# A change to a kernel

A Trainium2 kernel in raw Bass. Each change is traced through the code before it is run; then its result is given, and at the end why.

## The inputs

The reference program's inputs, by name, type and shape:

~~~text
x: float32 [16, 256, 512]
ctx_2048: float32 [16, 256, 512]
mask_BxS2_bf1: bool [16, 256]
L0_xattn_theta_w: float32 [128, 256]
L0_xattn_theta_b: float32 [128]
L0_xattn_phi_w: float32 [128, 256]
L0_xattn_phi_b: float32 [128]
L0_xattn_g_w: float32 [128, 256]
L0_xattn_g_b: float32 [128]
L0_xattn_w_w: float32 [256, 128]
L0_xattn_w_b: float32 [256]
L0_xattn_bn_gamma: float32 [256]
L0_xattn_bn_beta: float32 [256]
L0_xattn_bn_mean: float32 [256]
L0_xattn_bn_var: float32 [256]
L1_xattn_Wq: float32 [512, 512]
L1_xattn_Wk: float32 [512, 512]
L1_xattn_Wv: float32 [512, 512]
L1_xattn_Wo: float32 [512, 512]
L1_xattn_ln_gamma: float32 [512]
L1_xattn_ln_beta: float32 [512]
L1_xattn_gate: float32 [1]
~~~

## The kernel

This version passes the check below. Parts that the changes do not touch are left out, as marked.

~~~python
from contextlib import ExitStack
import concourse.bass as bass
from concourse import mybir
F32 = mybir.dt.float32
F32R = mybir.dt.float32r
U8 = mybir.dt.uint8
ALU = mybir.AluOpType
ACT = mybir.ActivationFunctionType
AX = mybir.AxisListType
P = 128
LN_EPS = 1e-5
BN_EPS = 1e-5
def two_layer_cross_attention(
    nc, x, ctx2, mask, wpgT, thT, ww, cols, pgb, wkT, wqT, wvT, woT, mask_bias, out,
):
    B, C, N = x.shape
    CI = thT.shape[1]
    H = 16
    DH = N // H
    KC = C // P
    KN = N // P
    G = H // 4
    RQ = 3 * DH
    R_MASK, R_M = RQ, RQ + 1
    R_ALL = RQ + 3
    SCALE = float(DH) ** -0.5
    assert C == 256 and N == 512 and CI == P and DH == 32
    V_THB, V_GAM, V_BET, V_MEAN, V_VAR, V_WB, V_LG, V_LB, V_GATE = 0, 1, 3, 5, 7, 9, 11, 15, 19
    NV = 20
    with ExitStack() as ctx:
        def sb(name, shape, dt=F32):
            return ctx.enter_context(nc.sbuf_tensor(name, shape, dt))
# ... lines 33 to 35 left out
        def sem(name, each_sample):
            s = ctx.enter_context(nc.semaphore(name))
            per[name] = each_sample
            return (s, name)
        def after(eng, s, sample, k):
            value = per[s[1]] * sample + k
            if isinstance(value, int) and value <= 0:
                return
            eng.wait_ge(s[0], value)
        def after_plain(eng, s, sample, k):
            if not isinstance(sample, int):
                eng.wait_ge(vec_in[0], 48)
            after(eng, s, sample, k)
        wpg = sb("wpg", [P, 2, KC, 2 * CI], F32R)
        thw = sb("thw", [P, 2, KC, CI], F32R)
        wwT = sb("wwT", [P, 2, C], F32R)
        wk = sb("wk", [P, 2, KN, N], F32R)
        wq = sb("wq", [P, 2, KN, N], F32R)
        wv = sb("wv", [P, 2, KN, N], F32R)
        wo = sb("wo", [P, 2, KN, N], F32R)
        vec = sb("vec", [P, NV])
        bias_pg = sb("bias_pg", [P, 2 * CI])
        ident = sb("ident", [P, P])
        ones = sb("ones", [P, DH])
        neg_half = sb("neg_half", [P, 2])
        bn_scale = sb("bn_scale", [P, KC])
        bn_shift = sb("bn_shift", [P, KC])
        bn_tmp = sb("bn_tmp", [P, KC])
        gate_t = sb("gate_t", [P, 1])
        mask8 = sb("mask8", [B, C], U8)
# ... lines 66 to 72 stand in the diff
        gp = sb("gp", [P, 2 * KC * N], F32R)
        ks = sb("ks", [P, 2, G, C], F32R)
        m32 = sb("m32", [P, 2, P])
        ms = sb("ms", [P, 2, P], F32R)
        as_ = sb("as_", [P, 2, C], F32R)
        ths = sb("ths", [P, 2, N], F32R)
        x1 = sb("x1", [P, KC, N])
        res = sb("res", [P, KC, N])
        a32 = sb("a32", [P, KN, C])
        kst = sb("kst", [P, H, C], F32R)
        qst = sb("qst", [P, H, C], F32R)
# ... lines 84 to 89 stand in the diff
        st6 = sb("st6", [P, KC, 6])
        mv = sb("mv", [P, KC, 2])
# ... lines 92 to 98 stand in the diff
        ck = cs[:, :, :].rearrange("p a (k n) -> p a k n", k=KC)
        gpv = gp[:, :].rearrange("p (m w a c) -> p m w a c", m=KN, w=2, a=2)
        qs = gp[:, :].rearrange("p (a g t) -> p a g t", a=2, g=G)
        m_bank_t = lambda b_: b_[:, :].rearrange("p (a c) -> p a c", a=2)
        ST = [bank("ST0"), bank("ST1")]
        PV = bank("PV")
        CB = [bank("C0"), bank("C1")]
# ... lines 106 to 112 stand in the diff
        setup_v = sem("setup_v", 0)
        setup_bn = sem("setup_bn", 0)
        setup_g = sem("setup_g", 0)
# ... lines 116 to 121 stand in the diff
        wwT_full = sem("wwT_full", 0)
        wwT_done = sem("wwT_done", 0)
        bias_stored = sem("bias_stored", 0)
        x_in, c_in = sem("x_in", 16), sem("c_in", 16)
        half_in = [sem(f"half{i}_in", 2 * 5 * 16) for i in range(2)]
        k_moved = [sem(f"k_moved{i}", 4) for i in range(2)]
        q_moved = [sem(f"q_moved{i}", 4) for i in range(2)]
        maskrow_in, mrow_in, stored = sem("maskrow_in", 16), sem("mrow_in", 32), sem("stored", 16)
        pg_full, th_full, aT_full = sem("pg_full", 2), sem("th_full", 1), sem("aT_full", 2)
        M_full, A_full, wy_full, x1T_full = sem("M_full", 1), sem("A_full", 1), sem("wy_full", 2), sem("x1T_full", 2)
        K_full, Q_full, V_full = sem("K_full", 2), sem("Q_full", 2), sem("V_full", 2)
        pre_full, mT_full = sem("pre_full", H), sem("mT_full", 1)
        ST_full, PV_full, O_full = sem("ST_full", H), sem("PV_full", G), sem("O_full", 2)
        pg32_done, pgH_done, pgL_done = sem("pg32_done", 2), sem("pgH_done", 2), sem("pgL_done", 2)
        thH_done, thL_done = sem("thH_done", 1), sem("thL_done", 1)
        a32_done, aH_done, aL_done = sem("a32_done", 4), sem("aH_done", 2), sem("aL_done", 2)
        m32_done, MH_done, ML_done = sem("m32_done", 2), sem("MH_done", 1), sem("ML_done", 1)
        AH_done, AL_done = sem("AH_done", 1), sem("AL_done", 1)
        x1_done, x1TH_done, x1TL_done = sem("x1_done", 2), sem("x1TH_done", 2), sem("x1TL_done", 2)
        KH_done, KL_done = sem("KH_done", 2), sem("KL_done", 2)
# ... lines 142 to 147 stand in the diff
        st6_done, mv_done, ve_done, rstd_done, xhat_done = (
            sem("st6_done", 2), sem("mv_done", 5), sem("ve_done", 1), sem("rstd_done", 1), sem("xhat_done", 2))
        mean_done = sem("mean_done", 1)
        xH_done, xL_done = sem("xH_done", 1), sem("xL_done", 1)
        cH_done, cL_done = sem("cH_done", 1), sem("cL_done", 1)
        small = pg32[:, :, :].rearrange("p a b -> p (a b)")
        s_wpg = small[:, 0:512].rearrange("p (k n) -> p k n", k=KC)
        s_th = small[:, 512:768].rearrange("p (k n) -> p k n", k=KC)
        s_ww = small[:, 768:1024].rearrange("p (k n) -> p k n", k=KC)
        stage = [pt[:, 4 * i:4 * i + 4, :] for i in range(2)]
        big = [(wk, wkT), (wq, wqT), (wv, wvT), (wo, woT)]
        STN = [8 * (k // 8) + 2 * (k % 4) + (k % 8) // 4 for k in range(H)]
        block = ctx.enter_context(nc.Block())
# ... lines 161 to 169 stand in the diff
                after_plain(sp, xL_done, s, 0)
                sp.dma_start(xin[:, :, :], x[s].rearrange("(k p) n -> p k n", p=P)).then_inc(x_in[0], 16)
            def low_rows(s, half, dst, low, row, done):
                after_plain(sp, done, s, half + 1)
                d = dst[:, :, :].rearrange("p (f j g) t -> p f j g t", f=2, j=4)
                for j in range(4):
                    sp.dma_start(d[row:row + DH, half, j, :, :].bitcast(F32),
                                 low[DH * j:DH * j + DH, 2 * half:2 * half + 2, :].bitcast(F32)
                                 ).then_inc(half_in[half][0], 16)
            def high_again(s, half, dst, row, moved):
                after_plain(sp, moved[half], s, 4)
                sp.dma_start(dst[row:row + DH, 8 * half:8 * half + 8, :].bitcast(F32),
                             dst[0:DH, 8 * half:8 * half + 8, :].bitcast(F32)).then_inc(half_in[half][0], 16)
            def stack_k(s, half):
                after_plain(sp, ST_full, s, 8 * half - 8)
                low_rows(s, half, kst, ks[:, 1, :, :], 2 * DH, KL_done)
                high_again(s, half, kst, DH, k_moved)
# ... lines 187 to 213 stand in the diff
                    stack_k(nb, 1)
                    if isinstance(nb, int) and nb == 0:
                        sp.wait_ge(stack_set[0], 2)
                    sp.dma_start(kst[R_MASK:R_MASK + 1, :, :].bitcast(F32),
                                 mask_bias[nb].rearrange("(o n) -> o n", o=1).unsqueeze(1).to_broadcast([1, H, C])
                                 ).then_inc(maskrow_in[0], 16)
                    stack_q(nb, 1)
                    for a, s in enumerate((mH_done, mL_done)):
                        after_plain(sp, s, nb, 1)
                        sp.dma_start(qst[R_M + a:R_M + a + 1, :, :].bitcast(F32), mrow[:, a, :].bitcast(F32)).then_inc(mrow_in[0], 16)
                if cb is not None:
                    after_plain(sp, out_done, cb, 2)
                    sp.dma_start(out[cb].rearrange("(k p) n -> p k n", p=P), res[:, :, :]).then_inc(stored[0], 16)
            turn(None, 0, 1)
            turn(0, 1, 2)
            with sp.Fori(1, B - 2) as i:
# ... lines 230 to 232 left out
            after_plain(sp, stored, B, 0)
        @block.gpsimd
        def _(pool):
            pool.memset(ident[:, :], 0.0).then_inc(ident_set[0], 1)
            pool.memset(ones[:, :], 1.0).then_inc(const_done[0], 1)
            pool.memset(neg_half[:, :], -0.5).then_inc(const_done[0], 1)
            pool.wait_ge(ident_set[0], 1)
            pool.affine_select(out=ident[:, :], in_=ident[:, :], compare_op=ALU.not_equal, fill=1.0,
                               base=0, pattern=[[-1, P]], channel_multiplier=1).then_inc(const_done[0], 1)
            def make_rstd(s):
                after(pool, ve_done, s, 1)
                pool.tensor_tensor(rstd[:, :], var_eps[:, :], neg_half[:, :], ALU.pow).then_inc(rstd_done[0], 1)
            def x_low(s):
                after(pool, xH_done, s, 1)
                pool.tensor_tensor(xs[:, 1, :], xin[:, :, :].rearrange("p k n -> p (k n)"),
                                   xs[:, 0, :].bitcast(F32), ALU.subtract).then_inc(xL_done[0], 1)
            def c_low(s):
                after(pool, cH_done, s, 1)
                pool.tensor_tensor(cs[:, 1, :], cin[:, :, :].rearrange("p k n -> p (k n)"),
                                   cs[:, 0, :].bitcast(F32), ALU.subtract).then_inc(cL_done[0], 1)
            pool.wait_ge(const_done[0], 3)
# ... lines 254 to 272 stand in the diff
                        src = pg32[:, 2 * i:2 * i + 2, :].rearrange("p m (w c) -> p m w c", w=2)
# ... lines 274 to 289 stand in the diff
                turn(i, i + 1, i + 2)
            turn(B - 2, B - 1, None)
            turn(B - 1, None, None)
        @block.scalar
        def _(act):
            def x_high(s):
                after(act, x_in, s, 16)
                after(act, Q_full, s, 0)
                act.activation(xs[:, 0, :], xin[:, :, :].rearrange("p k n -> p (k n)"), ACT.Copy).then_inc(xH_done[0], 1)
            def c_high(s):
# ... lines 300 to 328 stand in the diff
                    after(act, stored, cb, 0)
                    after(act, x1_done, cb, 2)
                    act.activation(res[:, :, :], x1[:, :, :], ACT.Copy).then_inc(res_done[0], 1)
                def a_high(i):
                    after(act, a32_done, nb, 2 * i + 2)
                    after(act, pg_full, nb, 2)
                    act.activation(aT[:, 0, 2 * i:2 * i + 2, :], a32[:, 2 * i:2 * i + 2, :], ACT.Copy
# ... lines 336 to 340 left out
                def high(full, bank_, dst, i, done, free, free_k):
                    after(act, free, nb, free_k)
                    after(act, full, nb, i + 1)
                    act.activation(dst[:, 0, 2 * i:2 * i + 2, :], bank_[:, :].rearrange("p (a t) -> p a t", a=2),
                                   ACT.Copy).then_inc(done[0], 1)
                k_high = lambda i: high(K_full, DB[i], ks, i, KH_done, pre_full, 0)
                q_high = lambda i: high(Q_full, DB[i], qs, i, QH_done, M_full, 1)
                x1T_high = lambda i: high(x1T_full, CB[i], x1T, i, x1TH_done, th_full, 1)
                def move(dst, src, half, j, done, moved):
# ... lines 350 to 352 left out
                    act.activation(dst[0:DH, n:n + 2, :], src[DH * j:DH * j + DH, 0, 2 * half:2 * half + 2, :].bitcast(F32),
                                   ACT.Copy).then_inc(moved[half][0], 1)
                k_move = lambda half, j: move(kst, ks, half, j, KH_done, k_moved)
                q_move = lambda half, j: move(qst, qs, half, j, QH_done, q_moved)
                def values(i):
                    if cb is not None:
                        after(act, PV_full, cb, 4)
                    after(act, V_full, nb, i + 1)
                    act.activation(vt[:, i, :], CB[i][:, :], ACT.Copy).then_inc(V_done[0], 1)
                S1, S2 = nb is not None, cb is not None
                if S1:
# ... lines 364 to 369 stand in the diff
                    k_high(0)
                if S2:
                    keep_x1()
                for k in range(4, 8):
                    exp(k)
                if S1:
# ... lines 376 to 399 stand in the diff
                    for j in range(4):
                        q_move(1, j)
# ... lines 402 to 410 stand in the diff
                turn(i, i + 1, i + 2)
            turn(B - 2, B - 1, None)
            turn(B - 1, None, None)
        @block.vector
        def _(dve):
            def stats(s):
                after(dve, c_in, s, 16)
                for k in range(KC):
                    dve.bn_stats(st6[:, k, :], cin[:, k, :]).then_inc(st6_done[0], 1)
                after(dve, st6_done, s, KC)
                dve.tensor_tensor(mv[:, :, 0], st6[:, :, 1], st6[:, :, 4], ALU.add).then_inc(mv_done[0], 1)
                dve.tensor_tensor(mv[:, :, 1], st6[:, :, 1], st6[:, :, 4], ALU.subtract).then_inc(mv_done[0], 1)
                dve.tensor_tensor(ve[:, :], st6[:, :, 2], st6[:, :, 5], ALU.add).then_inc(mv_done[0], 1)
                after(dve, mv_done, s, 3)
                dve.tensor_scalar(mean[:, :], mv[:, :, 0], 0.5, None, ALU.mult).then_inc(mean_done[0], 1)
                dve.tensor_scalar(ve2[:, :], ve[:, :], 1.0 / N, LN_EPS, ALU.mult, ALU.add).then_inc(mv_done[0], 1)
                dve.scalar_tensor_tensor(out=dsq[:, :], in0=mv[:, :, 1], scalar=0.25, in1=mv[:, :, 1],
# ... lines 428 to 452 stand in the diff
                              ALU.subtract).then_inc(setup_bn[0], 1)
            dve.wait_ge(setup_bn[0], 3)
            dve.tensor_tensor(bn_tmp[:, :], bn_shift[:, :], bn_scale[:, :], ALU.mult).then_inc(setup_bn[0], 1)
            for k in range(KC):
                dve.tensor_scalar(s_ww[:, k, :], s_ww[:, k, :], bn_scale[:, k:k + 1], None,
                                  ALU.mult).then_inc(ww_scaled[0], 1)
            dve.wait_ge(setup_bn[0], 4)
            dve.tensor_tensor(bn_shift[:, :], bn_tmp[:, :], vec[:, V_BET:V_BET + KC], ALU.add).then_inc(setup_bn[0], 1)
# ... lines 461 to 466 stand in the diff
            dve.tensor_tensor(wwT[:, 1, :], EB[:, 0:C], wwT[:, 0, :].bitcast(F32), ALU.subtract).then_inc(wwT_done[0], 1)
            dve.wait_ge(gate_done[0], 1)
            def turn(cb, nb, pb):
                def low(done_h, bank_, dst, hi, i, s, done):
                    after(dve, done_h, s, i + 1)
                    dve.tensor_tensor(dst, bank_[:, :].rearrange("p (a t) -> p a t", a=2), hi.bitcast(F32),
                                      ALU.subtract).then_inc(done[0], 1)
                def attended(g):
                    if cb is None:
# ... lines 476 to 482 stand in the diff
                    after(dve, rec_done, cb, g + 1)
                    dve.tensor_tensor(o32[:, g, :], PV[:, 0:C], rec[:, :], ALU.mult).then_inc(o32_done[0], 1)
                    if g % 2:
                        i = g // 2
                        after(dve, O_full, cb, 0)
                        after(dve, o32_done, cb, g + 1)
                        dve.tensor_copy(os_[:, 0, g - 1:g + 1, :], o32[:, g - 1:g + 1, :]).then_inc(oH_done[0], 1)
                if nb is not None:
                    after(dve, pgL_done, nb, 0)
                    for i in range(2):
                        after(dve, pg_full, nb, i + 1)
                        dve.tensor_tensor(pg32[:, 2 * i:2 * i + 2, :], CB[i][:, :].rearrange("p (m n) -> p m n", m=2),
                                          bias_pg[:, :].unsqueeze(1).to_broadcast([P, 2, 2 * CI]), ALU.add
# ... lines 496 to 500 left out
                    for i in range(2):
                        after(dve, aH_done, nb, i + 1)
                        dve.tensor_tensor(aT[:, 1, 2 * i:2 * i + 2, :], a32[:, 2 * i:2 * i + 2, :],
                                          aT[:, 0, 2 * i:2 * i + 2, :].bitcast(F32), ALU.subtract).then_inc(aL_done[0], 1)
                    after(dve, thH_done, nb, 1)
                    dve.scalar_tensor_tensor(out=ths[:, 1, :], in0=EB[:, :], scalar=vec[:, V_THB:V_THB + 1],
                                             in1=ths[:, 0, :].bitcast(F32), op0=ALU.add,
                                             op1=ALU.subtract).then_inc(thL_done[0], 1)
                    after(dve, M_full, nb, 1)
                    dve.tensor_scalar(m32[:, 0, :], EB[:, 0:P], 1.0 / N, None, ALU.mult).then_inc(m32_done[0], 1)
                    after(dve, m32_done, nb, 1)
                    dve.scalar_tensor_tensor(out=m32[:, 1, :], in0=EB[:, P:2 * P], scalar=1.0 / N, in1=m32[:, 0, :],
                                             op0=ALU.mult, op1=ALU.add).then_inc(m32_done[0], 1)
# ... lines 514 to 516 left out
                    dve.tensor_tensor(ms[:, 1, :], m32[:, 1, :], ms[:, 0, :].bitcast(F32),
                                      ALU.subtract).then_inc(ML_done[0], 1)
                    after(dve, A_full, nb, 1)
                    dve.tensor_copy(as_[:, 0, :], EB[:, 0:C]).then_inc(AH_done[0], 1)
                    after(dve, AH_done, nb, 1)
                    dve.tensor_tensor(as_[:, 1, :], EB[:, 0:C], as_[:, 0, :].bitcast(F32),
                                      ALU.subtract).then_inc(AL_done[0], 1)
                k_low = lambda i: low(KH_done, DB[i], ks[:, 1, 2 * i:2 * i + 2, :], ks[:, 0, 2 * i:2 * i + 2, :],
                                      i, nb, KL_done)
                q_low = lambda i: low(QH_done, DB[i], qs[:, 1, 2 * i:2 * i + 2, :], qs[:, 0, 2 * i:2 * i + 2, :],
# ... lines 527 to 529 left out
                def sum_x1():
                    if cb is not None:
                        after(dve, res_done, cb, 1)
                    for i in range(KC):
                        after(dve, wy_full, nb, i + 1)
                        dve.scalar_tensor_tensor(out=x1[:, i, :], in0=CB[i][:, :], scalar=bn_shift[:, i:i + 1],
                                                 in1=xin[:, i, :], op0=ALU.add, op1=ALU.add).then_inc(x1_done[0], 1)
                def maximum(n):
                    after(dve, pre_full, nb, n + 1)
                    dve.tensor_reduce(mx[:, :, n], DB[n % 2][:, :].rearrange("p (a s) -> p a s", a=2),
                                      AX.X, ALU.max).then_inc(max_done[0], 1)
                def final(i):
                    after(dve, O_full, cb, i + 1)
                    after(dve, res_done, cb, 1)
                    dve.scalar_tensor_tensor(out=res[:, i, :], in0=CB[i][:, :], scalar=gate_t[:, 0:1],
                                             in1=res[:, i, :], op0=ALU.mult, op1=ALU.add).then_inc(out_done[0], 1)
                S1, S2 = nb is not None, cb is not None
                if S1:
# ... lines 548 to 550 left out
                if S1:
# ... lines 552 to 557 left out
                if S1:
                    q_low(0)
                if S2:
                    attended(2)
                if S1:
                    q_low(1)
                if S2:
                    attended(3)
                if pb is not None:
                    stats(pb)
# ... lines 568 to 583 stand in the diff
                    maximum(15)
                    after(dve, mT_full, nb, 1)
                    dve.tensor_copy(mrow[:, 0, :], EB[0:H, 0:C]).then_inc(mH_done[0], 1)
                    after(dve, mH_done, nb, 1)
                    dve.tensor_tensor(mrow[:, 1, :], EB[0:H, 0:C], mrow[:, 0, :].bitcast(F32),
                                      ALU.subtract).then_inc(mL_done[0], 1)
            turn(None, 0, 1)
            turn(0, 1, 2)
            with dve.Fori(1, B - 2) as i:
                turn(i, i + 1, i + 2)
            turn(B - 2, B - 1, None)
# ... lines 595 to 616 stand in the diff
                last = None
                for n, (k, a, b) in enumerate(jobs):
                    if only is None or n in only:
                        last = pe.matmul(dst, left(a, k), right(b, k), start=(n == 0), stop=(n == len(jobs) - 1))
                return last
            def turn(cb, nb, pb):
                def phi_g():
                    after(pe, cH_done, nb, 1)
                    after(pe, cL_done, nb, 1)
                    after(pe, V_done, nb, 0)
                    for m in range(KN):
                        if cb is not None and m % 2 == 0:
                            after(pe, out_done, cb, 0) if m else after(pe, out_done, cb, -1)
                        last = product(CB[m // 2][:, (m % 2) * 256:(m % 2) * 256 + 256], KC,
                                       lambda a, k: ck[:, a, k, m * P:(m + 1) * P], lambda b, k: wpg[:, b, k, :])
                        if m % 2:
                            last.then_inc(pg_full[0], 1)
                def theta():
                    after(pe, xH_done, nb, 1)
                    after(pe, xL_done, nb, 1)
                    after(pe, mL_done, nb, 0)
                    if isinstance(nb, int) and nb == 0:
                        pe.wait_ge(wwT_done[0], 2)
                    product(EB[:, :], KC, lambda a, k: thw[:, a, k, :], lambda b, k: xk[:, b, k, :]
                            ).then_inc(th_full[0], 1)
                def m_product():
                    after(pe, pgL_done, nb, 2)
                    after(pe, thL_done, nb, 1)
                    for m in range(KN):
                        for a in range(2):
                            last = pe.matmul(EB[:, 0:2 * P], gpv[:, m, 1, a, :],
                                             gpv[:, m, 0, :, :].rearrange("p a c -> p (a c)"),
                                             start=(m == 0 and a == 0), stop=(m == KN - 1 and a == 1))
                    last.then_inc(M_full[0], 1)
                def a_product():
                    after(pe, ML_done, nb, 1)
                    product(EB[:, 0:C], 1, lambda a, k: ms[:, a, :], lambda b, k: wwT[:, b, :]).then_inc(A_full[0], 1)
                def w_y():
                    after(pe, AL_done, nb, 1)
                    for i in range(KC):
                        product(CB[i][:, :], 1, lambda a, k: as_[:, a, i * P:(i + 1) * P],
                                lambda b, k: ths[:, b, :]).then_inc(wy_full[0], 1)
                def x1_transposed():
                    after(pe, x1_done, nb, 2)
                    for d in range(KN):
                        for s in range(KC):
                            last = pe.transpose(CB[d // 2][:, (d % 2) * C + s * P:(d % 2) * C + (s + 1) * P],
                                                x1[:, s, d * P:(d + 1) * P], ident[:, :])
                        if d % 2:
# ... lines 666 to 672 stand in the diff
                    if g % 2:
# ... lines 674 to 680 stand in the diff
                    last = product(DB[g // 2][:, (g % 2) * C:(g % 2) * C + C], KN,
                                   lambda a, k: wq[:, a, k, g * P:(g + 1) * P], lambda b, k: x1T[:, b, k, :])
                    if g % 2:
                        last.then_inc(Q_full[0], 1)
                def scores(n):
                    if n == 0:
                        after(pe, maskrow_in, nb, 16)
                        pe.wait_ge(stack_set[0], 2) if isinstance(nb, int) and nb == 0 else None
# ... lines 689 to 692 left out
                    else:
                        after(pe, max_done, nb, n - 1)
                    for t in range(2):
                        last = pe.matmul(DB[n % 2][:, t * C:(t + 1) * C], qst[0:R_MASK + 1, n, t * P:(t + 1) * P],
                                         kst[0:R_MASK + 1, n, :], start=True, stop=True)
                    last.then_inc(pre_full[0], 1)
                def scores_t(k):
                    if cb is None:
# ... lines 701 to 703 left out
                    after(pe, exp_done, cb, max(k - 1, 0))
                    n = STN[k]
                    for s in range(2):
                        last = pe.matmul(ST[k % 2][:, s * C:(s + 1) * C], kst[0:R_ALL, n, s * P:(s + 1) * P],
                                         qst[0:R_ALL, n, :], start=True, stop=True)
                    last.then_inc(ST_full[0], 1)
                def attend(g):
                    if cb is None:
                        return
                    if g == 0:
# ... lines 714 to 727 stand in the diff
                        i, w = divmod(q, 12)
                        last = product(CB[i][:, :], KN, lambda a, k: aT[:, a, k, i * P:(i + 1) * P],
                                       lambda b, k: wv[:, b, k, :], only=(w,))
                        if w == 11:
                            last.then_inc(V_full[0], 1)
                def o_matmuls(lo, hi):
# ... lines 734 to 739 stand in the diff
                        last = product(CB[i][:, :], KN, lambda a, k: os_[:, a, k, i * P:(i + 1) * P],
                                       lambda b, k: wo[:, b, k, :], only=(w,))
                        if w == 11:
                            last.then_inc(O_full[0], 1)
                S1, S2 = nb is not None, cb is not None
                beside = {k: [] for k in range(-1, H)}
                if S1:
# ... lines 747 to 757 left out
                    beside[14] = [lambda: q_tile(3)]
                if S2:
                    for g in range(G - 1):
                        beside[4 * g + 5].insert(0, lambda g=g: attend(g))
                for k in range(-1, H):
                    if k >= 0:
                        scores_t(k)
# ... lines 765 to 771 stand in the diff
                for n in range(H):
                    if S1:
                        if n < 8:
                            v_matmuls(3 + 21 * n // 8, 3 + 21 * (n + 1) // 8)
                        scores(n)
                    if S2 and n >= 8:
                        o_matmuls(24 * (n - 8) // 7 if n < 15 else 24, min(24, 24 * (n - 7) // 7))
                if pb is not None:
                    a_transposed(pb)
                if S1:
                    after(pe, max_done, nb, H)
                    for t in range(2):
# ... lines 784 to 790 stand in the diff
            turn(B - 2, B - 1, None)
            turn(B - 1, None, None)
def kernel(**inputs):
    import numpy as np
    import concourse.bacc as bacc
    from concourse.bass_utils import run_bass_kernel_spmd
# ... lines 797 to 803 left out
    arrays = {
# ... lines 805 to 808 left out
        "thT": a["L0_xattn_theta_w"].T,
        "ww": a["L0_xattn_w_w"],
# ... lines 811 to 821 left out
    B, C, N = a["x"].shape
    args.append(nc.dram_tensor("mask_bias", (B, C), F32, kind="Internal").ap())
    args.append(nc.dram_tensor("out", (B, C, N), F32, kind="ExternalOutput").ap())
# ... lines 825 to 827 left out
~~~

## The check

Each version is built for the chip and then run in the instruction-level simulator with its race detector on. The run must end, and the outputs must be finite and agree with the reference within bounds. A version can fail by a data race, a semaphore race, a deadlock, NaN or inf, wrong values, a read of memory that it has not written, or a refusal by the build. The simulator fills memory that was never written with NaN and refuses most reads of bytes that still belong to an earlier tile. The race detector takes semaphore waits and drains, with what follows from them, as order. Queue order serves between TensorE's matmuls and transposes, except in the row-tile case below; on another engine it does not order a compute instruction's write after an earlier compute instruction's read, whatever the distance. It also counts as data races, when nothing orders them, two engines on one PSUM bank and 32-partition quadrant, reads included; two matmuls from different row tiles of one tiling mode into one bank and quadrant; and two Pool instructions in which different Q7 cores both read or both write the same 16 partitions, the cores being counted from each operand's start partition. A wait on an engine's compute instruction covers its earlier compute instructions. Most reads of SBUF or PSUM bytes last written under another tensor's name are refused, padding included.

## Change 1, to the kernel above

~~~diff
--- before.py
+++ after.py
@@ -66,7 +66,6 @@
         mask_row = sb("mask_row", [B, C], F32R)
         xin = sb("xin", [P, KC, N])
         cin = sb("cin", [P, KC, N])
-        xhat = sb("xhat", [P, KC, N])
         xs = sb("xs", [P, 2, KC * N], F32R)
         cs = sb("cs", [P, 2, KC * N], F32R)
         pg32 = sb("pg32", [P, KN, 2 * CI])
@@ -84,6 +83,7 @@
         vt = sb("vt", [P, KC, N])
         pt = sb("pt", [P, 8, 2 * C])
         rec = sb("rec", [P, C])
+        pts = sb("pts", [P, 4, C])
         os_ = sb("os_", [P, 2, G, C], F32R)
         mx = sb("mx", [P, 2, H])
         mrow = sb("mrow", [H, 2, C], F32R)
@@ -92,7 +92,7 @@
         ve, ve2, dsq, mean = (sb(n, [P, KC]) for n in ("ve", "ve2", "dsq", "mean"))
         var_eps = sb("var_eps", [P, KC])
         rstd = sb("rstd", [P, KC])
-        o32 = xhat[:, :, :].rearrange("p k n -> p (k n)").rearrange("p (g t) -> p g t", g=G)
+        o32 = a32
         x1T = xs[:, :, :].rearrange("p a (k t) -> p a k t", k=KN)
         aT = cs[:, :, :].rearrange("p a (k t) -> p a k t", k=KN)
         xk = xs[:, :, :].rearrange("p a (k n) -> p a k n", k=KC)
@@ -106,7 +106,7 @@
         DB = [bank("D0"), bank("D1")]
         EB = bank("E")
         vec_in = sem("vec_in", 0)
-        stage_in = [sem(f"stage_in{i}", 0) for i in range(5)]
+        stage_in = [sem(f"stage_in{i}", 0) for i in range(6)]
         const_done = sem("const_done", 0)
         stack_set = sem("stack_set", 0)
         ident_set = sem("ident_set", 0)
@@ -116,6 +116,7 @@
         gate_done = sem("gate_done", 0)
         w_high = sem("w_high", 0)
         w_low = sem("w_low", 0)
+        wk_low = sem("wk_low", 0)
         small_high = sem("small_high", 0)
         small_low = sem("small_low", 0)
         ww_scaled = sem("ww_scaled", 0)
@@ -142,6 +143,7 @@
         QH_done, QL_done = sem("QH_done", 2), sem("QL_done", 2)
         V_done = sem("V_done", 2)
         max_done, mH_done, mL_done = sem("max_done", H), sem("mH_done", 1), sem("mL_done", 1)
+        pts_done = sem("pts_done", H)
         exp_done, rec_done, o32_done = sem("exp_done", H), sem("rec_done", G), sem("o32_done", G)
         oH_done, oL_done, out_done = sem("oH_done", 2), sem("oL_done", 2), sem("out_done", 2)
         res_done = sem("res_done", 1)
@@ -161,9 +163,7 @@
         @block.sync
         def _(sp):
             def load_c(s):
-                after_plain(sp, xhat_done, s, 0)
-                after_plain(sp, cH_done, s, 0)
-                after_plain(sp, cL_done, s, 0)
+                after_plain(sp, aT_full, s, 0)
                 sp.dma_start(cin[:, :, :], ctx2[s].rearrange("(k p) n -> p k n", p=P)).then_inc(c_in[0], 16)
             def load_x(s):
                 after_plain(sp, x1_done, s, 0)
@@ -187,27 +187,33 @@
             def stack_q(s, half):
                 low_rows(s, half, qst, qs[:, 1, :, :], DH, QL_done)
                 high_again(s, half, qst, 2 * DH, q_moved)
+            def load_weight(n):
+                if n >= 2:
+                    sp.wait_ge(w_high[0], n - 1)
+                    sp.wait_ge((wk_low if n == 2 else w_low)[0], 1)
+                sp.dma_start(stage[n % 2], big[n][1].rearrange("(k p) n -> p k n", p=P)).then_inc(stage_in[n][0], 16)
+            load_c(0)
             sp.dma_start(small[:, 0:512], wpgT.rearrange("(k p) n -> p k n", p=P)).then_inc(stage_in[4][0], 16)
-            sp.dma_start(s_th, thT.rearrange("(k p) n -> p k n", p=P)).then_inc(stage_in[4][0], 16)
-            sp.dma_start(s_ww, ww.rearrange("(k p) n -> p k n", p=P)).then_inc(stage_in[4][0], 16)
-            load_c(0)
             load_x(0)
             sp.dma_start(vec[:, :], cols).then_inc(vec_in[0], 16)
+            sp.dma_start(s_th, thT.rearrange("(k p) n -> p k n", p=P)).then_inc(stage_in[5][0], 16)
+            sp.dma_start(s_ww, ww.rearrange("(k p) n -> p k n", p=P)).then_inc(stage_in[5][0], 16)
             sp.dma_start(bias_pg[:, :], pgb).then_inc(vec_in[0], 16)
+            load_weight(0)
+            load_weight(1)
             sp.dma_start(mask8[:, :], mask).then_inc(vec_in[0], 16)
-            for i in range(4):
-                if i >= 2:
-                    sp.wait_ge(w_high[0], i - 1)
-                    sp.wait_ge(w_low[0], i - 1)
-                sp.dma_start(stage[i % 2], big[i][1].rearrange("(k p) n -> p k n", p=P)).then_inc(stage_in[i][0], 16)
             sp.wait_ge(setup_v[0], 1)
             sp.dma_start(mask_bias, mask_row[:, :].bitcast(F32)).then_inc(bias_stored[0], 16)
+            load_weight(2)
+            load_c(1)
             sp.wait_ge(bias_stored[0], 16)
             def turn(cb, nb, pb):
-                if pb is not None:
+                if pb is not None and cb is not None:
                     load_c(pb)
                 if nb is not None:
                     stack_k(nb, 0)
+                    if cb is None:
+                        load_weight(3)
                     if pb is not None:
                         load_x(pb)
                     stack_q(nb, 0)
@@ -254,19 +260,23 @@
             make_rstd(0)
             pool.wait_ge(setup_bn[0], 1)
             pool.tensor_tensor(bn_tmp[:, :], bn_scale[:, :], neg_half[:, :], ALU.pow).then_inc(setup_g[0], 1)
-            c_low(0)
             x_low(0)
-            pool.wait_ge(xL_done[0], 1)
-            pool.memset(kst[RQ:P, :, :].bitcast(F32), -1.0).then_inc(stack_set[0], 1)
-            pool.wait_ge(stack_set[0], 1)
-            pool.memset(qst[RQ:P, :, :].bitcast(F32), 1.0).then_inc(stack_set[0], 1)
-            pool.wait_ge(stack_set[0], 2)
-            for n in range(4):
+            def set_rows(stack, value):
+                pool.memset(stack[RQ:P, :, :].bitcast(F32), value).then_inc(stack_set[0], 1)
+                pool.wait_ge(stack_set[0], 1 if stack is kst else 2)
+            def cut_low(n):
                 pool.wait_ge(w_high[0], n + 1)
                 w = big[n][0]
                 pool.tensor_tensor(w[:, 1, :, :], stage[n % 2], w[:, 0, :, :].bitcast(F32),
                                    ALU.subtract).then_inc(w_low[0], 1)
+            pool.wait_ge(xL_done[0], 1)
+            set_rows(kst, -1.0)
             def turn(cb, nb, pb):
+                def out_low(i):
+                    after(pool, oH_done, cb, i + 1)
+                    pool.tensor_tensor(os_[:, 1, 2 * i:2 * i + 2, :], o32[:, 2 * i:2 * i + 2, :],
+                                       os_[:, 0, 2 * i:2 * i + 2, :].bitcast(F32),
+                                       ALU.subtract).then_inc(oL_done[0], 1)
                 if nb is not None:
                     for i in range(2):
                         after(pool, pgH_done, nb, i + 1)
@@ -274,16 +284,26 @@
                         pool.tensor_tensor(gpv[:, 2 * i:2 * i + 2, :, 1, :], src,
                                            gpv[:, 2 * i:2 * i + 2, :, 0, :].bitcast(F32),
                                            ALU.subtract).then_inc(pgL_done[0], 1)
-                if cb is not None:
-                    for i in range(2):
-                        after(pool, oH_done, cb, i + 1)
-                        pool.tensor_tensor(os_[:, 1, 2 * i:2 * i + 2, :], o32[:, 2 * i:2 * i + 2, :],
-                                           os_[:, 0, 2 * i:2 * i + 2, :].bitcast(F32),
-                                           ALU.subtract).then_inc(oL_done[0], 1)
+                if cb is None:
+                    for n in range(1, 3):
+                        cut_low(n)
+                    pool.wait_ge(w_low[0], 2)
+                    set_rows(qst, 1.0)
+                    cut_low(3)
+                else:
+                    for k in range(H):
+                        after(pool, exp_done, cb, k + 1)
+                        if k % 4 == 0:
+                            after(pool, PV_full, cb, k // 4)
+                        pool.tensor_tensor(pts[:, k % 4, :], pt[:, k % 8, 0:C], pt[:, k % 8, C:2 * C],
+                                           ALU.add).then_inc(pts_done[0], 1)
+                        if k == 11:
+                            out_low(0)
+                    out_low(1)
                 if pb is not None:
                     make_rstd(pb)
+                    c_low(pb)
                     x_low(pb)
-                    c_low(pb)
             turn(None, 0, 1)
             turn(0, 1, 2)
             with pool.Fori(1, B - 2) as i:
@@ -300,29 +320,32 @@
                 after(act, c_in, s, 16)
                 after(act, V_full, s, 0)
                 act.activation(cs[:, 0, :], cin[:, :, :].rearrange("p k n -> p (k n)"), ACT.Copy).then_inc(cH_done[0], 1)
-            def a_transposed_out(s):
+            def a_transposed_out(s, cb):
                 after(act, aL_done, s, 0)
+                if cb is not None:
+                    after(act, oL_done, cb, 2)
                 for d in range(KN):
                     after(act, aT_full, s, d // 2 + 1)
                     act.activation(a32[:, d, :], DB[d // 2][:, (d % 2) * C:(d % 2) * C + C], ACT.Identity,
                                    bias=vec[:, V_LB + d:V_LB + d + 1],
                                    scale=vec[:, V_LG + d:V_LG + d + 1]).then_inc(a32_done[0], 1)
+            def cut_high(n):
+                act.wait_ge(stage_in[n][0], 16)
+                act.activation(big[n][0][:, 0, :, :], stage[n % 2], ACT.Copy).then_inc(w_high[0], 1)
             c_high(0)
             x_high(0)
             act.wait_ge(vec_in[0], 48)
-            a_transposed_out(0)
+            cut_high(0)
+            a_transposed_out(0, None)
             act.activation(gate_t[:, :], vec[:, V_GATE:V_GATE + 1], ACT.Tanh).then_inc(gate_done[0], 1)
-            for n in range(4):
-                act.wait_ge(stage_in[n][0], 16)
-                act.activation(big[n][0][:, 0, :, :], stage[n % 2], ACT.Copy).then_inc(w_high[0], 1)
             def turn(cb, nb, pb):
                 def exp(k):
                     if cb is None:
                         return
                     if k % 4 == 0:
                         after(act, PV_full, cb, max(k // 4 - 1, 0))
-                    if k == 0 and isinstance(cb, int) is False:
-                        act.wait_ge(w_low[0], 4)
+                    if k == 0 and isinstance(cb, int) and cb == 0:
+                        act.wait_ge(w_low[0], 3)
                     after(act, ST_full, cb, k + 1)
                     act.activation(pt[:, k % 8, :], ST[k % 2][:, :], ACT.Exp, scale=SCALE).then_inc(exp_done[0], 1)
                 def keep_x1():
@@ -364,6 +387,8 @@
                     a_high(0)
                     a_high(1)
                     theta_high()
+                    if cb is None:
+                        cut_high(1)
                 for k in range(4):
                     exp(k)
                 if S1:
@@ -376,24 +401,24 @@
                     k_high(1)
                     x1T_high(0)
                     x1T_high(1)
+                    if cb is None:
+                        cut_high(2)
                 for k in range(8, 12):
                     exp(k)
                     if S1:
                         k_move(0, k - 8)
                 if S1:
                     q_high(0)
+                    q_move(0, 0)
+                    q_move(0, 1)
                 exp(12)
                 if S1:
-                    q_move(0, 0)
+                    q_move(0, 2)
+                    q_move(0, 3)
                 exp(13)
-                if S1:
-                    q_move(0, 1)
                 exp(14)
-                if S1:
-                    q_move(0, 2)
                 exp(15)
                 if S1:
-                    q_move(0, 3)
                     q_high(1)
                     for j in range(4):
                         k_move(1, j)
@@ -402,9 +427,11 @@
                     values(0)
                     values(1)
                 if pb is not None:
+                    if cb is None:
+                        cut_high(3)
+                    c_high(pb)
                     x_high(pb)
-                    c_high(pb)
-                    a_transposed_out(pb)
+                    a_transposed_out(pb, cb)
             turn(None, 0, 1)
             turn(0, 1, 2)
             with act.Fori(1, B - 2) as i:
@@ -428,25 +455,29 @@
                                          op0=ALU.mult, op1=ALU.mult).then_inc(mv_done[0], 1)
                 after(dve, mv_done, s, 5)
                 dve.tensor_tensor(var_eps[:, :], ve2[:, :], dsq[:, :], ALU.add).then_inc(ve_done[0], 1)
-            def normalise(s, o_sample):
-                after(dve, aT_full, s, 0)
-                if o_sample is not None:
-                    after(dve, oL_done, o_sample, 2)
+            def normalise(s):
+                after(dve, cH_done, s, 1)
+                after(dve, cL_done, s, 1)
                 after(dve, rstd_done, s, 1)
                 after(dve, mean_done, s, 1)
                 for k in range(KC):
-                    dve.tensor_scalar(xhat[:, k, :], cin[:, k, :], mean[:, k:k + 1], rstd[:, k:k + 1],
+                    dve.tensor_scalar(cin[:, k, :], cin[:, k, :], mean[:, k:k + 1], rstd[:, k:k + 1],
                                       ALU.subtract, ALU.mult).then_inc(xhat_done[0], 1)
             stats(0)
+            dve.wait_ge(stage_in[4][0], 16)
+            dve.tensor_copy(wpg[:, 0, :, :], s_wpg).then_inc(small_high[0], 1)
+            dve.wait_ge(small_high[0], 1)
+            dve.tensor_tensor(wpg[:, 1, :, :], s_wpg, wpg[:, 0, :, :].bitcast(F32), ALU.subtract).then_inc(small_low[0], 1)
+            after(dve, cH_done, 0, 1)
+            dve.tensor_tensor(cs[:, 1, :], cin[:, :, :].rearrange("p k n -> p (k n)"),
+                              cs[:, 0, :].bitcast(F32), ALU.subtract).then_inc(cL_done[0], 1)
             dve.wait_ge(vec_in[0], 48)
             dve.tensor_scalar(bn_scale[:, :], vec[:, V_VAR:V_VAR + KC], BN_EPS, None, ALU.add).then_inc(setup_bn[0], 1)
-            dve.wait_ge(stage_in[4][0], 48)
-            dve.tensor_copy(wpg[:, 0, :, :], s_wpg).then_inc(small_high[0], 1)
+            dve.wait_ge(stage_in[5][0], 32)
             dve.tensor_copy(thw[:, 0, :, :], s_th).then_inc(small_high[0], 1)
             dve.wait_ge(small_high[0], 2)
-            dve.tensor_tensor(wpg[:, 1, :, :], s_wpg, wpg[:, 0, :, :].bitcast(F32), ALU.subtract).then_inc(small_low[0], 1)
             dve.tensor_tensor(thw[:, 1, :, :], s_th, thw[:, 0, :, :].bitcast(F32), ALU.subtract).then_inc(small_low[0], 1)
-            normalise(0, None)
+            normalise(0)
             dve.wait_ge(setup_g[0], 1)
             dve.tensor_tensor(bn_scale[:, :], bn_tmp[:, :], vec[:, V_GAM:V_GAM + KC], ALU.mult).then_inc(setup_bn[0], 1)
             dve.tensor_tensor(bn_shift[:, :], vec[:, V_WB:V_WB + KC], vec[:, V_MEAN:V_MEAN + KC],
@@ -461,6 +492,8 @@
             dve.tensor_scalar(rec[0:B, :], mask8[:, :], 1.0, 3e38, ALU.subtract, ALU.mult).then_inc(setup_bn[0], 1)
             dve.wait_ge(setup_bn[0], 6)
             dve.tensor_scalar(mask_row[:, :], rec[0:B, :], 1e3, None, ALU.mult).then_inc(setup_v[0], 1)
+            dve.wait_ge(w_high[0], 1)
+            dve.tensor_tensor(wk[:, 1, :, :], stage[0], wk[:, 0, :, :].bitcast(F32), ALU.subtract).then_inc(wk_low[0], 1)
             dve.wait_ge(wwT_full[0], 1)
             dve.tensor_copy(wwT[:, 0, :], EB[:, 0:C]).then_inc(wwT_done[0], 1)
             dve.wait_ge(wwT_done[0], 1)
@@ -476,7 +509,7 @@
                         return
                     if g == 0:
                         if nb is not None:
-                            after(dve, aT_full, nb, 2)
+                            after(dve, aL_done, nb, 2)
                         after(dve, oL_done, cb, 0)
                     after(dve, PV_full, cb, g + 1)
                     dve.reciprocal(rec[:, :], PV[:, C:2 * C]).then_inc(rec_done[0], 1)
@@ -568,16 +601,18 @@
                 if S1:
                     for n in range(8):
                         maximum(n)
-                if pb is not None:
-                    normalise(pb, cb)
                 if S1:
                     for n in range(8, 12):
                         maximum(n)
                 if S2:
                     final(0)
                 if S1:
-                    for n in range(12, 15):
-                        maximum(n)
+                    maximum(12)
+                    maximum(13)
+                if pb is not None:
+                    normalise(pb)
+                if S1:
+                    maximum(14)
                 if S2:
                     final(1)
                 if S1:
@@ -595,22 +630,23 @@
             turn(B - 1, None, None)
         @block.tensor
         def _(pe):
+            def a_transposed(s_):
+                after(pe, xhat_done, s_, 2)
+                for d in range(KN):
+                    if d % 2 == 0:
+                        after(pe, max_done, s_, d // 2 - 1)
+                    for s in range(KC):
+                        last = pe.transpose(DB[d // 2][:, (d % 2) * C + s * P:(d % 2) * C + (s + 1) * P],
+                                            cin[:, s, d * P:(d + 1) * P], ident[:, :])
+                    if d % 2:
+                        last.then_inc(aT_full[0], 1)
             pe.wait_ge(const_done[0], 3)
+            a_transposed(0)
             pe.wait_ge(ww_scaled[0], 2)
             for k in range(KC):
                 last = pe.transpose(EB[:, k * P:(k + 1) * P], s_ww[:, k, :], ident[:, :])
             last.then_inc(wwT_full[0], 1)
             pe.wait_ge(small_low[0], 2)
-            def a_transposed(s_):
-                after(pe, xhat_done, s_, 2)
-                after(pe, max_done, s_, 0)
-                for d in range(KN):
-                    for s in range(KC):
-                        last = pe.transpose(DB[d // 2][:, (d % 2) * C + s * P:(d % 2) * C + (s + 1) * P],
-                                            xhat[:, s, d * P:(d + 1) * P], ident[:, :])
-                    if d % 2:
-                        last.then_inc(aT_full[0], 1)
-            a_transposed(0)
             PASSES = ((0, 0), (0, 1), (1, 0))
             def product(dst, depth, left, right, only=None):
                 jobs = [(k, a, b) for k in range(depth) for a, b in PASSES]
@@ -666,7 +702,7 @@
                             last.then_inc(x1T_full[0], 1)
                 def k_tile(g):
                     if g == 0:
-                        pe.wait_ge(w_low[0], 1) if isinstance(nb, int) and nb == 0 else None
+                        pe.wait_ge(wk_low[0], 1) if isinstance(nb, int) and nb == 0 else None
                         after(pe, aL_done, nb, 2)
                     last = product(DB[g // 2][:, (g % 2) * C:(g % 2) * C + C], KN,
                                    lambda a, k: wk[:, a, k, g * P:(g + 1) * P], lambda b, k: aT[:, b, k, :])
@@ -674,7 +710,7 @@
                         last.then_inc(K_full[0], 1)
                 def q_tile(g):
                     if g == 0:
-                        pe.wait_ge(w_low[0], 2) if isinstance(nb, int) and nb == 0 else None
+                        pe.wait_ge(w_low[0], 1) if isinstance(nb, int) and nb == 0 else None
                         after(pe, x1TL_done, nb, 2)
                     if g % 2 == 0:
                         after(pe, KL_done, nb, g // 2 + 1)
@@ -714,14 +750,15 @@
                         after(pe, V_done, cb, 2)
                     after(pe, exp_done, cb, 4 * g + 4)
                     after(pe, o32_done, cb, g)
-                    for part in range(2):
-                        for s in range(2):
-                            for j in range(4):
-                                h = 4 * g + j
-                                left = ones[:, :] if part else vt[:, s, DH * h:DH * h + DH]
-                                last = pe.matmul(PV[DH * j:DH * j + DH, part * C:(part + 1) * C], left,
-                                                 pt[:, (g % 2) * 4 + j, s * C:(s + 1) * C],
-                                                 start=(s == 0), stop=(s == 1))
+                    for s in range(2):
+                        for j in range(4):
+                            h = 4 * g + j
+                            pe.matmul(PV[DH * j:DH * j + DH, 0:C], vt[:, s, DH * h:DH * h + DH],
+                                      pt[:, (g % 2) * 4 + j, s * C:(s + 1) * C], start=(s == 0), stop=(s == 1))
+                    after(pe, pts_done, cb, 4 * g + 4)
+                    for j in range(4):
+                        last = pe.matmul(PV[DH * j:DH * j + DH, C:2 * C], ones[:, :], pts[:, j, :],
+                                         start=True, stop=True)
                     last.then_inc(PV_full[0], 1)
                 def v_matmuls(lo, hi):
                     for q in range(lo, hi):
@@ -734,6 +771,8 @@
                     for q in range(lo, hi):
                         i, w = divmod(q, 12)
                         if w == 0:
+                            if isinstance(cb, int) and cb == 0:
+                                pe.wait_ge(w_low[0], 3)
                             if nb is not None:
                                 after(pe, V_done, nb, i + 1)
                             after(pe, oL_done, cb, 2)
@@ -765,7 +804,7 @@
                     for job in beside[k]:
                         job()
                 if S1:
-                    pe.wait_ge(w_low[0], 3) if isinstance(nb, int) and nb == 0 else None
+                    pe.wait_ge(w_low[0], 2) if isinstance(nb, int) and nb == 0 else None
                     v_matmuls(0, 3)
                 if S2:
                     attend(G - 1)
@@ -784,7 +823,6 @@
                         last = pe.transpose(EB[0:H, t * P:(t + 1) * P], mx[:, t, :], ident[:, :])
                     last.then_inc(mT_full[0], 1)
             turn(None, 0, 1)
-            pe.wait_ge(w_low[0], 4)
             turn(0, 1, 2)
             with pe.Fori(1, B - 2) as i:
                 turn(i, i + 1, i + 2)
~~~

### Trace

1. Hunks in order.
- `xhat` [P,KC,N] goes, `pts` [P,4,C] comes, `o32 = a32`.
- `stage_in` has 6 entries; `wk_low` and `pts_done` (H per sample) are new.
- SP: `load_c` waits only `aT_full`; loads reordered; `load_weight` replaces the loop; `load_c(1)` comes before the turns.
- Pool: `c_low(0)` removed, `set_rows`, `cut_low` for n=1..3, the `pts` sums, `out_low`, c before x.
- Act: `cut_high` spread out, `a_transposed_out(s, cb)`, q moves earlier.
- DVE: `normalise` in place on `cin` and later; sample 0's `cs` low half and `wk`'s low half; small weights reordered.
- PE: `a_transposed` reads `cin` and waits `d // 2 - 1`; `attend` sums through `pts`; the `w_low` thresholds fall.

2. Space. `xhat` held 2*512*4 = 4096 bytes per partition; `pts` holds 4*256*4 = 4096. The sum is unchanged. `a32` is [P,4,C], the shape `o32` had.

3. Can `cin` be overwritten too early? In `normalise(s)` the waits are `cH_done`, `cL_done`, `rstd_done`, `mean_done`. Act's copy and the low subtraction have both read `cin`; `rstd_done` follows `ve_done`, which follows DVE's own `bn_stats` through `st6_done`. PE waits `xhat_done` 2, then transposes `cin`. The next `load_c(s)` waits `aT_full` 2s: 2 for s=1, 4 for s=2. That covers every reader by the chain, the removed waits included. The rewriting of `mean` in `stats(s+1)` follows `c_in`, hence `aT_full`, hence `normalise(s)`.

4. `cL_done` now has two incrementers, DVE for sample 0 and Pool afterwards. Can Pool's meet the wait for 1? `c_low(1)` waits `cH_done` 2; `c_high(1)` waits `V_full` 2, whose PE work follows `phi_g`'s wait on `cL_done` 1 and DVE's `normalise(0)`. The increments are ordered.

5. `a32` shared with `o32`. Act writes sample pb after `oL_done` cb 2, which follows both `oH_done` (DVE's copy) and Pool's reads. DVE's `attended(0)` writes after `aL_done` nb 2, and each `aL` waited on the matching `aH`. In the last turn nb is None: the last `aL` was waited for a turn earlier and `oL_done` 2*cb covers `out_low`. No gap appears.

6. `pts` ring. Pool writes `pts[:, k % 4]` from `pt[:, k % 8]` after `exp_done` k+1. At k=0,4,8,12 it waits `PV_full` 4cb+0,1,2,3, so the previous group's matmuls have read the slots. `attend(g)` waits `pts_done` 4g+4. Act's exp(8) waits `PV_full` 1, which includes Pool's reads of pt 0..3, since PE had waited on `pts_done` 4. At k=0 of the next sample the wait is all four groups. All operands are fp32 SBUF, legal on Pool.

7. PV flags. In quadrant j, s=0 starts columns 0:C and s=1 accumulates; then the ones matmul starts columns C:2C. The Trainium skill's PSUM page says `first_mm` clears bits and not data, over the bank and the written quadrants. Both value matmuls are finished by then, so the data stay. All K is 128 rows, so no second row tile. The denominator is the same sum over 256 rows, halves added first.

8. Stage slots. `load_weight(2)` overwrites stage 0 after `w_high` 1 and `wk_low` 1. `load_weight(3)` overwrites stage 1 after `w_high` 2 and `w_low` 1. Low cuts now count wq=1, wv=2, wo=3: `q_tile` waits 1, the values 2, `o_matmuls` 3, and exp(0) for cb=0 waits 3. `cut_low(3)` itself waited on `w_high` 4, so act's read of `pt` is covered. `pg32` is first overwritten after `pg_full`, which PE reaches only after `small_low` 2 and the `wwT` transposes.

9. Pool cores. The `memset` calls start at partition 96, others at 0, so different cores write the same partitions. The first comes after `xL_done` 1, then waits `stack_set` 1. Before the second, `w_low` 2 covers both cuts and the earlier `pgL` work; `stack_set` 2 follows, before `cut_low(3)`. The mask row DMA and `scores(0)` wait `stack_set` 2.

10. DB banks. `a_transposed(pb)` waits `max_done` 16pb-1 for DB0: that is `maximum(14)`, the last on the even bank. For DB1 it waits 16pb, `maximum(15)`. PE writing DB0 beside DVE reading DB1 uses different banks. For sample 0 both values are nonpositive and no maximum has run.

11. Deadlock at start-up? DVE `normalise(0)` needs act's `c_high(0)`, its own cL and Pool's rstd; all precede any wait back. PE transposes, then SP's `load_c(1)` passes. `load_weight(3)` follows `stack_k(0,0)`, which needs `k_moved`; act reaches k=8..11 after `cut_high(2)`, whose DMA was issued earlier. Act's `cut_high(3)` comes after `values(1)`; PE's V matmuls need only `w_low` 2. DVE then waits at `normalise(1)` with 14 maxima done; `c_high(1)` needs only V_full, reached at n=7.

12. Deadlock in a middle turn? Pool k=8 waits `PV_full` 2, from `attend(1)` beside 9, which needs pts 8. `scores_t(13)` needs exp 12, which does not need Pool beyond group 1. `out_low(0)` after k=11 needs `attended(1)`; k=12 needs `attend(2)`, whose pts 12 are already done. `attend(3)` needs pts 16, then `out_low(1)` releases `o_matmuls`. `final(1)` comes at n=14, which needs 13 maxima. `maximum(14)` follows `normalise(pb)`, itself dependent on `cL`: Pool gets there after `out_low(1)`. No cycle closes.

13. The q moves before exp(12) touch half 0, stack slots 0..3, read by scores k=0, 1, 4 and 5 per `STN`. The wait in `move` is in left-out lines; exp(11) was already issued behind `ST_full` 12, so these reads are complete in any case.

14. Forecast: no fault is found. The riskiest new access is the in-place write of `cin`, closed by `cH_done` and `cL_done` before it and `aT_full` before the reload. A pass is expected, with residual risk in left-out waits.

Verdict before the run: it passes the check (chance of passing: 84 in 100).

### Result

The version passed the check.

## Why change 1 passed

A near version failed with a data race:

~~~text
RaceCondition: Serialization hazard (Pool instruction with Q7 core 0 writing SBUF partitions 96-111 then Pool instruction with Q7 core 6 writing SBUF partitions 96-111): the earlier instruction is Pool instruction #13 and engine Pool is only synchronized with Pool instructions through #12 when the current instruction issues; two Q7 cores both reading, or both writing, the same 16 SBUF partitions at the same time can corrupt data and hang the Pool engine (seen on trn2 hardware). Make the Pool engine wait for the earlier instruction's completion before it issues the current one.
Earlier instruction:
[cut]
~~~

From that version to this one:

~~~diff
--- before.py
+++ after.py
@@ -263,7 +263,6 @@
             x_low(0)
             def set_rows(stack, value):
-                if stack is qst:
-                    pool.wait_ge(stack_set[0], 1)
                 pool.memset(stack[RQ:P, :, :].bitcast(F32), value).then_inc(stack_set[0], 1)
+                pool.wait_ge(stack_set[0], 1 if stack is kst else 2)
             def cut_low(n):
                 pool.wait_ge(w_high[0], n + 1)
@@ -289,4 +288,5 @@
                     for n in range(1, 3):
                         cut_low(n)
+                    pool.wait_ge(w_low[0], 2)
                     set_rows(qst, 1.0)
                     cut_low(3)
~~~

The riskiest place is Pool's start-up order. `memset(stack[RQ:P, ...])` starts at partition 96, so, by the settled rule that cores are counted from an operand's start, core 0 writes 96-111. Pool operands that start at 0 have core 6 write 96-111. The Trainium skill says consecutive Pool instructions are no barrier between Q7 cores, so a completion wait must stand at each switch.

Three lines do this: `pool.wait_ge(xL_done[0], 1)` before the `kst` memset, and two more, the first of these two run once per memset. In `set_rows`, `pool.wait_ge(stack_set[0], 1 if stack is kst else 2)` follows each memset: it separates the `kst` memset from the first `gpv` low-half subtraction, and the `qst` memset from `cut_low(3)`. `pool.wait_ge(w_low[0], 2)` separates `cut_low(2)` from the `qst` memset.

The near version waited for `stack_set` 1 only just before the `qst` memset, and had neither the trailing waits nor the `w_low` wait. Its message has core 0 writing 96-111, then core 6, so a memset came first. The likely pair is the `kst` memset and the first `gpv` subtraction: that one's wait, `pgH_done`, does not depend on `stack_set`. The message's cut text does not name it. The passing kernel before the change waited for `stack_set` 1 and 2 right after its memsets. Chip behaviour of this version: not run.

The trace in hindsight. Step 9 decided it: it found the core mismatch and quoted `stack_set` 1, `w_low` 2 and `stack_set` 2 in their places, though it did not name the `gpv` subtraction as the first follower.

Step 11 is false in "`c_high(1)` needs only V_full": the code also has `after(act, c_in, s, 16)`, a wait for 32 at sample 1. The printed `load_c(1)`, behind `aT_full` 2, supplies it, so the conclusion stands.

Step 13 notes that the wait in `move` is left out, but its conclusion about the stack slots rests on the printed `ST_full` wait of `exp(11)`, so it stands. The result settles the doubt about left-out waits for the simulator only.

To carry over. When a change moves Pool memsets that start at partition 96 among Pool instructions that start at partition 0, check for a completion wait at every switch in both directions, placed before the very next Pool instruction.
